# A change to a kernel

A Trainium2 kernel in raw Bass. Each change is traced through the code before it is run; then its result is given, and at the end why.

## The inputs

From the reference program:

~~~python
kernel_name = 'mk_seq_preln_d1_jaxref_r8_117a78'
~~~

The reference program's inputs, by name, type and shape:

~~~text
L0_attn_x: float32 [4, 512, 128]
L0_attn_ln_gamma: float32 [128]
L0_attn_ln_beta: float32 [128]
L0_attn_in_proj_w: float32 [512, 128]
L0_attn_conv_w: float32 [256, 4]
L0_attn_conv_b: float32 [256]
L0_attn_x_proj_w: float32 [40, 256]
L0_attn_dt_proj_w: float32 [256, 8]
L0_attn_dt_proj_b: float32 [256]
L0_attn_A_log: float32 [256, 16]
L0_attn_D: float32 [256]
L0_attn_out_proj_w: float32 [128, 256]
L0_ffn_centroids: float32 [8, 128]
L0_ffn_ln_g: float32 [8, 128]
L0_ffn_ln_b: float32 [8, 128]
L0_ffn_w1: float32 [8, 512, 128]
L0_ffn_b1: float32 [8, 512]
L0_ffn_w2: float32 [8, 128, 512]
L0_ffn_b2: float32 [8, 128]
~~~

## The kernel

This version passes the check below. Parts that the changes do not touch are left out, as marked.

~~~python
from contextlib import ExitStack
import concourse.bass as bass
from concourse import mybir
ALU = mybir.AluOpType
ACT = mybir.ActivationFunctionType
AX = mybir.AxisListType
F32 = mybir.dt.float32
BF16 = mybir.dt.bfloat16
EPS = 1e-5
P = 128
def build(nc, x, ln_gamma, ln_beta, in_proj_w, conv_w, conv_b, x_proj_w, dt_proj_w, dt_proj_b, A_log, D,
          out_proj_w, centroids, ln_g, ln_b, w1, b1, w2, b2, out):
    B, L, DM = x.shape
    DI, NS = A_log.shape
    R = dt_proj_w.shape[1]
    K = conv_w.shape[1]
    E, F, _ = w1.shape
    TB = L // P
    NC = DI // P
    NF = F // P
    BC = 2 * NS
    PADL = K - 1
    EXPERTS = 8
    SCATTERS = 6
    LAG = 2
    AHEAD = 3
    GROUPS = (tuple(range(B - 1)), (B - 1,))
    NG = len(GROUPS)
    NT = [len(g) * TB + E - 1 for g in GROUPS]
    ROUNDS = [len(g) * TB for g in GROUPS]
    FIRST = [sum(NT[:g]) for g in range(NG + 1)]
# ... lines 32 to 38 left out
    with ctx:
        def sb(name, shape, dt=F32):
            return ctx.enter_context(nc.sbuf_tensor(name, shape, dt))
        def ps(name, shape, dt=F32):
            return ctx.enter_context(nc.psum_tensor(name, shape, dt))
        def sem(name):
            return ctx.enter_context(nc.semaphore(name))
# ... lines 46 to 55 left out
        ident = sb("ident", [P, P])
# ... lines 57 to 59 left out
        Aneg = sb("Aneg", [P, NC, NS])
        winT = sb("winT", [P, NC, K, P])
        wzT = sb("wzT", [P, DI])
        xpT = sb("xpT", [P, NC, 3 * BC + R])
        dtwT = sb("dtwT", [P, NC, P])
        woT = sb("woT", [P, NC, DM])
        w1T = w1_raw[:, :, :].rearrange("p (e j) d -> p e (j d)", e=E)
        w2T = w2_raw[:, :, :].rearrange("p e (j d) -> p e j d", j=NF)
        lnb_diag = sb("lnb_diag", [P, E, E])
        b1_split = sb("b1_split", [E, 3, F], BF16)
        b1_rows = sb("b1_rows", [3, E, F], BF16)
        ones16 = sb("ones16", [P, P], BF16)
        before32 = sb("before32", [P, P])
        before = sb("before", [P, P], BF16)
# ... lines 74 to 87 left out
        xres = [sb(f"xres{i}", [P, TB, DM]) for i in range(2)]
        hT = sb("hT", [P, PADL + L])
        room = sb("room", [P, 5, NC, L])
        u, uD, av, ww, lw = (room[:, i] for i in range(5))
# ... lines 92 to 148 left out
        hh = sb("hh", [P, NF, P])
        b1_sb = hh[0:E, :, :].rearrange("p j s -> p (j s)")
        b1_rest = hn[0:E, :]
        yg = xe
        res = base
# ... lines 154 to 156 left out
        psF = [ps(f"psF{i}", [P, 512]) for i in range(2)]
        psU = ps("psU", [P, 512])
        psD = ps("psD", [P, 512])
        x_tiles = [nc.dram_tensor(f"x_tiles{g}", [NT[g] * P, DM], F32).ap() for g in range(NG)]
        y_tiles = [nc.dram_tensor(f"y_tiles{g}", [NT[g] * P, DM], F32).ap() for g in range(NG)]
        b1_turn = nc.dram_tensor("b1_turn", [E, 3, F], BF16).ap()
        CHUNKS = [[(lo, min(lo + 4, NT[g])) for lo in range(0, NT[g], 4)] for g in range(NG)]
        S = {}
        for name in """vec_in win_in convw_in xp_in dtw_in wo_in alog_in b2_in w1_in w2_in
                ident_ok pick_ok pads_ok firstw_ok vecT_mm vec_ok tap_ok win_mm win_ok small_mm small_ok
                aexp_ok aneg_ok w1_mm w1_ok w2_mm w2_ok diag_ok b1_mm b1_split_ok b1_turn_in b1_rows_in w1g_ok b1_in
                ones_ok before_ok consts_ok zero_ok tiles_zero rank_ok
                hot16_ok rank_mm slot_ok te_ok xsT_mm xsT_ok up_mm relu_ok hh_mm hh_ok down_mm ys_ok gate_ok
                stat_ok xh_ok xres_ok hT_mm hT_ok conv_mm u_ok uD_ok z_mm zs_ok xp_mm rest_ok parts_ok
                dtlow_ok dt_mm av_ok rv_ok zz_ok ww_ok lw_ok nc_ok tv_ok dt_ok dtu_ok
                Bb_mm dBu_ok Cb_mm Cb_ok dA_ok h_ok hC_ok sum_mm
                yz_ok yzT_mm yzT_ok op_mm x1_ok nr_ok xe_ok base_ok xeT_mm xeT_ok aff_mm mx_ok gex_ok hot_ok
                hotT_mm hotT_ok b2_mm b2_ok res_ok
                vv_ok y_ok vv2_ok y2_ok lny_ok dve_chain""".split():
            S[name] = sem(name)
        x_in = [sem(f"x_in{b}") for b in range(B)]
        stored = [sem(f"stored{b}") for b in range(B)]
        scattered = [sem(f"scattered{g}") for g in range(NG)]
        y_stored = [sem(f"y_stored{g}") for g in range(NG)]
        gathered = [sem(f"gathered{b}") for b in range(B)]
        xs_in = [[sem(f"xs_in{g}_{i}") for i in range(len(CHUNKS[g]))] for g in range(NG)]
        def col(name, i=0):
            return vec[:, rows[name] + i:rows[name] + i + 1]
        FRONT = (("front_moments", 0), ("front_root", 1), ("front_norm", 2), ("front_turn", 3), ("front_conv0", 4),
                 ("front_conv1", 5), ("front_z", 6), ("front_silu", 6), ("front_xproj", 7), ("front_uD", 8),
                 ("front_low", 8), ("front_parts", 9), ("front_dt", 9), ("front_abs", 9), ("front_exp", 10),
                 ("front_rounding", 11), ("front_sub", 11), ("front_log", 11), ("front_add", 12),
                 ("front_dtu", 14), ("front_res", 15))
        TAIL = (("tail_turn", 0), ("tail_proj", 1), ("tail_moments", 2), ("tail_root", 3), ("tail_norm", 4),
                ("tail_xeT", 5), ("tail_base", 6), ("tail_aff", 6), ("tail_choose", 6), ("tail_gate", 7),
                ("tail_rank", 7), ("tail_hot", 7), ("tail_bias", 8))
        TAIL_SOON = (("tail_turn", 0), ("tail_proj", 1), ("tail_moments", 1), ("tail_root", 2), ("tail_norm", 2),
                     ("tail_xeT", 3), ("tail_base", 3), ("tail_aff", 4), ("tail_choose", 4), ("tail_gate", 5),
                     ("tail_rank", 5), ("tail_hot", 6), ("tail_bias", 7))
        LAST = 140
        agenda = [[] for _ in range(LAST + 1)]
        for b in range(1, B):
            for name, at in FRONT:
                agenda[NS * (b - 1) + at].append((name, b))
        routed = []
        for b in range(B):
            begin = NS * (b + 1) + (10 if b < B - 2 else 3 if b < B - 1 else 1)
            for name, at in TAIL if b < B - 2 else TAIL_SOON:
                agenda[begin + at].append((name, b))
                if name == "tail_rank":
                    for g in range(NG):
                        if b == GROUPS[g][-1]:
                            agenda[begin + at].append(("route", g))
                            blocks = [(b2, j) for b2 in GROUPS[g] for j in range(TB)]
                            for i, block_ in enumerate(blocks):
                                agenda[begin + at + i // SCATTERS].append(("scatter", block_))
                            routed.append(begin + at + (len(blocks) - 1) // SCATTERS)
                            agenda[routed[g]].append(("load_tiles", g))
        for e in range(E):
            agenda[EXPERTS + e].append(("turn_expert", e))
            agenda[EXPERTS + E + e // 3].append(("b1_shift", e))
            agenda[EXPERTS + E + 4 + e].append(("gamma_w1", e))
        agenda[EXPERTS + E + 3].append(("split_b1", 0))
        at = 0
        done = []
        for g in range(NG):
            begin, at = at, max(at, routed[g] + 2)
            for m in range(FIRST[g], FIRST[g + 1] + 1):
                if g and at == begin and m == FIRST[g]:
                    continue
                last = m == FIRST[g + 1]
                up = m if not last or g + 1 < NG and routed[g + 1] + 2 <= at else None
                agenda[at].insert(0 if at > NS * B else len(agenda[at]),
                                  ("tile", (up, m - 1 if m > FIRST[g] else None, at > NS * B)))
                at += 1
            done.append(at)
# ... lines 233 to 238 left out
        def first_late(d):
            return d == min(s[1][1] for a in agenda for s in a if s[0] == "tile" and s[1][2] and s[1][1] is not None)
        def steps(n, have):
            for name, i in agenda[n]:
                if name in have:
                    have[name](i)
        block = ctx.enter_context(nc.Block())
        @block.sync
        def _(sp_):
            def load_x(b):
                if b >= 2:
                    sp_.wait_ge(S["xh_ok"], b - 1)
                    sp_.wait_ge(S["xres_ok"], b - 1)
                sp_.dma_start(xt[b % 2][:, :, :], x[b].rearrange("(j p) d -> p j d", p=P)).then_inc(x_in[b], 16)
# ... lines 253 to 258 left out
            for name, v in (("ln_g", ln_g), ("ln_b", ln_b), ("cent", centroids)):
                sp_.dma_start(vec_rows[rows[name]:rows[name] + E, :], v).then_inc(S["vec_in"], 16)
            sp_.dma_start(b1_sb[:, :], b1).then_inc(S["b1_in"], 16)
            load_x(1)
            for e in range(E):
# ... lines 264 to 271 left out
            load_x(2)
            sp_.wait_ge(S["b1_split_ok"], 3)
            sp_.dma_start(b1_turn, b1_split[:, :, :]).then_inc(S["b1_turn_in"], 16)
            sp_.wait_ge(S["b1_turn_in"], 16)
            sp_.dma_start(b1_rows[:, :, :], b1_turn.rearrange("e i f -> i e f")).then_inc(S["b1_rows_in"], 16)
            load_x(3)
            def load_tiles(g):
                sp_.wait_ge(scattered[g], 16 * TB * len(GROUPS[g]))
                if g:
                    sp_.wait_ge(S["hC_ok"], B * NS)
                for (lo, hi), xs_ok in zip(CHUNKS[g], xs_in[g]):
                    sp_.dma_start(xs[g][:, lo:hi, :], x_tiles[g][lo * P:hi * P, :].rearrange("(i p) d -> p i d", p=P))\
                       .then_inc(xs_ok, 16)
            def store_tiles(g):
                for lo, hi in CHUNKS[g]:
                    sp_.wait_ge(S["ys_ok"], FIRST[g] + hi)
                    sp_.dma_start(y_tiles[g][lo * P:hi * P, :].rearrange("(i p) d -> p i d", p=P), ys[g][:, lo:hi, :])\
                       .then_inc(y_stored[g], 16)
# ... lines 290 to 293 left out
        def _(pe):
            def turn_weights_0():
                pe.wait_ge(S["ident_ok"], 2)
                pe.wait_ge(S["vec_in"], 16 * 8)
                pe.transpose(psF[0][:, 0:n_rows], vec_rows[:, :], ident[0:n_rows, 0:n_rows])\
                  .then_inc(S["vecT_mm"], 1)
                for c in range(NC):
                    pe.wait_ge(S["tap_ok"], K * (c + 1))
                    bank = (psU, psD)[c]
                    for k in range(K):
                        t = pe.transpose(bank[:, k * P:(k + 1) * P], win_tap[:, c, k, :], ident[:, :])
                    t.then_inc(S["win_mm"], 1)
                for c in range(NC):
                    t = pe.transpose(psF[1][:, c * P:(c + 1) * P], win_raw[:, NC + c, :], ident[:, :])
                t.then_inc(S["win_mm"], 1)
                pe.wait_ge(S["xp_in"], 16)
                pe.wait_ge(S["dtw_in"], 16)
                pe.wait_ge(S["wo_in"], 16)
                pe.wait_ge(S["vec_ok"], 1)
                pe.wait_ge(S["win_ok"], 1)
                for c in range(NC):
                    pe.transpose(psF[0][:, c * 64:c * 64 + R + BC], xp_raw[:, c * P:(c + 1) * P],
                                 ident[0:R + BC, 0:R + BC])
                    pe.transpose(psU[0:R, c * P:(c + 1) * P], dtw_raw[:, c, :], ident[:, :])
                for c in range(NC):
                    t = pe.transpose(psF[0][:, 128 + c * P:128 + (c + 1) * P], wo_raw[:, c * P:(c + 1) * P],
                                     ident[:, :])
                t.then_inc(S["small_mm"], 1)
            def turn_expert(e):
                pe.wait_ge(S["w1_in"], 16 * E)
                pe.wait_ge(S["w2_in"], 16 * E)
                if e == 0:
                    pe.wait_ge(S["u_ok"], 2 * 2)
                else:
                    pe.wait_ge(S["w1_ok"], e)
                for j in range(NF):
                    t = pe.transpose(psU[:, j * P:(j + 1) * P], w1_raw[:, e * NF + j, :], ident[:, :])
                t.then_inc(S["w1_mm"], 1)
                if e:
                    pe.wait_ge(S["w2_ok"], e)
                for j in range(NF):
                    t = pe.transpose(psD[:, j * P:(j + 1) * P], w2_raw[:, e, j * P:(j + 1) * P], ident[:, :])
                t.then_inc(S["w2_mm"], 1)
            def b1_shift(e):
                if e == 0:
                    pe.wait_ge(S["w1_ok"], E)
                    pe.wait_ge(S["diag_ok"], 1)
                    pe.wait_ge(S["b1_in"], 16)
                pe.matmul(psU[0:E, :], lnb_diag[:, e, :], w1T[:, e, :], start=(e == 0), stop=False)
                if e == E - 1:
                    pe.matmul(psU[0:E, :], ident[0:E, 0:E], b1_sb[:, :], start=False, stop=True)\
                      .then_inc(S["b1_mm"], 1)
            def front_turn(b):
                if b == 0:
                    pe.wait_ge(S["small_ok"], 4)
                elif b != 2:
                    pe.wait_ge(S["u_ok"], 2 * b)
                else:
                    pe.wait_ge(S["b1_split_ok"], 3)
                pe.wait_ge(S["xh_ok"], b + 1)
                for j in range(TB):
                    t = pe.transpose(psU[:, j * P:(j + 1) * P], xh[:, j, :], ident[:, :])
                t.then_inc(S["hT_mm"], 1)
            def front_conv(b, c):
                pe.wait_ge(S["hT_ok"], b + 1)
                if c == 0:
                    if b == 0:
                        pe.wait_ge(S["win_ok"], 2)
                        pe.wait_ge(S["pads_ok"], 1)
                    elif b != 2:
                        pe.wait_ge(S["u_ok"], 2 * b)
                    else:
                        pe.wait_ge(S["w2_ok"], E)
                bank = (psD, psU)[c]
                for k in range(K):
                    t = pe.matmul(bank[:, :], winT[:, c, k, :], hT[:, k:k + L], start=(k == 0), stop=(k == K - 1))
                t.then_inc(S["conv_mm"], 1)
            def front_z(b):
                for i in range(2):
                    if b == 0:
                        pe.wait_ge(S["small_ok"], 4)
                    else:
                        pe.wait_ge(S["rv_ok"], 2 * b)
                    if b >= 3:
                        pe.wait_ge(S["b2_ok"], b - 2)
                    for j in range(2):
                        t = pe.matmul(psF[i][:, j * DI:(j + 1) * DI],
                                      hT[:, PADL + (2 * i + j) * P:PADL + (2 * i + j + 1) * P], wzT[:, :],
                                      start=True, stop=True)
                    t.then_inc(S["z_mm"], 1)
            def front_xproj(b):
                pe.wait_ge(S["u_ok"], 2 * b + 2)
                pe.wait_ge(S["zs_ok"], 2 * b + 1)
                for c in range(NC):
                    t = pe.matmul(psF[0][0:3 * BC + R, :], xpT[:, c, :], u[:, c, :], start=(c == 0), stop=(c == NC - 1))
                t.then_inc(S["xp_mm"], 1)
            def front_dt(b):
                pe.wait_ge(S["dtlow_ok"], b + 1)
                pe.wait_ge(S["rest_ok"], b + 1)
                pe.wait_ge(S["zs_ok"], 2 * b + 2)
                for c in range(NC):
                    pe.matmul(psF[c][:, :], dtwT[3 * BC:3 * BC + R, c, :], dtlow[3 * BC:3 * BC + R, :],
                              start=True, stop=True).then_inc(S["dt_mm"], 1)
            def spread_B(n):
                b, s = divmod(n, NS)
                pe.wait_ge(S["parts_ok"], b + 1)
                if n:
                    pe.wait_ge(S["dBu_ok"], n)
                pe.matmul(psB[:, :], pick[:, s:s + 1].broadcast_to([3 * BC, P]), parts[b % 2][:, :], start=True, stop=True)\
                  .then_inc(S["Bb_mm"], 1)
            def spread_C(n):
                b, s = divmod(n, NS)
                if n:
                    pe.wait_ge(S["Cb_ok"], n)
                pe.matmul(psC[:, :], pick[:, NS + s:NS + s + 1].broadcast_to([3 * BC, P]), parts[b % 2][:, :], start=True, stop=True)\
                  .then_inc(S["Cb_mm"], 1)
            def add_up(src, first):
                for j in range(TB):
                    for c in range(NC):
                        t = pe.matmul(psY[:, j, c * P:(c + 1) * P], src[:, c, j * P:(j + 1) * P], ident[:, :],
                                      start=first and j % 2 == 0 and c == 0, stop=True, is_transpose=True,
                                      skip_group_check=True)
                return t
            def sum_state(n):
                b, s = divmod(n, NS)
                if s == 0:
                    if b:
                        pe.wait_ge(S["yz_ok"], b)
                    pe.wait_ge(S["uD_ok"], 2 * b + 2)
                    add_up(uD, True)
                pe.wait_ge(S["hC_ok"], n + 1)
                add_up(hC[n % AHEAD], False).then_inc(S["sum_mm"], 1)
            def tail_turn(b):
                pe.wait_ge(S["yz_ok"], b + 1)
                pe.wait_ge(S["rv_ok"], 2 * min(b + 3, B))
                if b:
                    pe.wait_ge(S["b2_ok"], b)
                for c in range(NC):
                    for j in range(TB):
                        t = pe.transpose(psF[c][:, j * P:(j + 1) * P], yz[:, j, c * P:(c + 1) * P], ident[:, :])
                    t.then_inc(S["yzT_mm"], 1)
            def tail_proj(b):
                pe.wait_ge(S["yzT_ok"], 2 * b + 2)
                for j in range(TB):
                    for c in range(NC):
                        t = pe.matmul(psF[0][:, j * DM:(j + 1) * DM], yzT[:, c, j * P:(j + 1) * P], woT[:, c, :],
                                      start=(c == 0), stop=(c == NC - 1))
                t.then_inc(S["op_mm"], 1)
            def tail_xeT(b):
                pe.wait_ge(S["xe_ok"], b + 1)
                for j in range(TB):
                    t = pe.transpose(psF[1][:, j * P:(j + 1) * P], xe[b][:, j, :], ident[:, :])
                t.then_inc(S["xeT_mm"], 1)
            def tail_aff(b):
                pe.wait_ge(S["xeT_ok"], b + 1)
                pe.wait_ge(S["x1_ok"], b + 1)
                for j in range(TB):
                    t = pe.matmul(psF[0][:, j * E:(j + 1) * E], xeT[:, j * P:(j + 1) * P],
                                  vec[:, rows["cent"]:rows["cent"] + E], start=True, stop=True)
                t.then_inc(S["aff_mm"], 1)
            def tail_rank(b):
                pe.wait_ge(S["hot16_ok"], b + 1)
                pe.wait_ge(S["ones_ok"], 1)
                pe.wait_ge(S["before_ok"], 3)
                for j in range(TB + 1):
                    for i in range(min(j, TB)):
                        t = pe.matmul(psF[0][:, j * E:(j + 1) * E], ones16[:, :], hot16[:, i, :],
                                      start=(i == 0), stop=(j == TB and i == TB - 1))
                    if j < TB:
                        pe.matmul(psF[0][:, j * E:(j + 1) * E], before[:, :], hot16[:, j, :],
                                  start=(j == 0), stop=True)
                t.then_inc(S["rank_mm"], 1)
            def tail_hot(b):
                pe.wait_ge(S["hot_ok"], b + 1)
                for j in range(TB):
                    t = pe.transpose(psF[1][0:E, j * P:(j + 1) * P], hot[b][:, j, :], ident[:, :])
                t.then_inc(S["hotT_mm"], 1)
            def tail_bias(b):
                pe.wait_ge(S["hotT_ok"], b + 1)
                pe.wait_ge(S["b2_in"], 16)
                pe.wait_ge(S["rank_ok"], b + 1)
                for j in range(TB):
                    t = pe.matmul(psF[0][:, j * DM:(j + 1) * DM], hotT[:, j * P:(j + 1) * P], b2_sb[:, :],
                                  start=True, stop=True)
                t.then_inc(S["b2_mm"], 1)
            expert = {}
            def take(m, late):
                g = 0 if m < FIRST[1] else 1
                i = m - FIRST[g]
                if i == 0:
# ... lines 484 to 495 left out
                elif m:
                    pe.wait_ge(S["relu_ok"], m)
                bank = psC if late else psU
                pe.transpose(bank[:, 0:P], xs[g][:, i, :], ident[:, :]).then_inc(S["xsT_mm"], 1)
                expert[m] = pe.value_load(te[g][0:1, i:i + 1], min_val=0, max_val=E - 1)
            def tile(step):
# ... lines 502 to 504 left out
                if d is not None:
                    pe.wait_ge(S["relu_ok"], d + 1)
                    if late:
                        pe.wait_ge(S["hh_ok"], d)
                    if d and (not late or first_late(d)):
                        pe.wait_ge(S["ys_ok"], d)
                    for j in range(NF):
                        t = pe.transpose(psD[:, j * P:(j + 1) * P], hn[:, j * P:(j + 1) * P], ident[:, :])
                    t.then_inc(S["hh_mm"], 1)
                if m is not None:
                    pe.wait_ge(S["xsT_ok"], m + 1)
                    if late:
                        pe.wait_ge(S["relu_ok"], m)
                    pe.matmul(psU[:, :], ones16[0:3, :], b1_rows[:, bass.ds(expert[m], 1), :],
                              start=True, stop=False)
                    pe.matmul(psU[:, :], xsT[:, :], w1T[:, bass.ds(expert[m], 1), :], start=False, stop=True)\
                      .then_inc(S["up_mm"], 1)
                if d is not None:
                    pe.wait_ge(S["hh_ok"], d + 1)
                    if late:
                        pe.wait_ge(S["dBu_ok"], B * NS)
                        pe.wait_ge(S["ys_ok"], d)
                    bank = psB if late else psD
                    for j in range(NF):
                        t = pe.matmul(bank[:, 0:DM], hh[:, j, :], w2T[:, bass.ds(expert[d], 1), j, :],
                                      start=(j == 0), stop=(j == NF - 1))
                    t.then_inc(S["down_mm"], 1)
            have = dict(tail_turn=tail_turn, tail_proj=tail_proj, tail_xeT=tail_xeT, tail_aff=tail_aff,
                        tail_rank=tail_rank, tail_hot=tail_hot, tail_bias=tail_bias, tile=tile, turn_expert=turn_expert,
                        b1_shift=b1_shift, front_turn=front_turn,
                        front_conv0=lambda b: front_conv(b, 0), front_conv1=lambda b: front_conv(b, 1), front_z=front_z, front_xproj=front_xproj, front_dt=front_dt)
            turn_weights_0()
            front_turn(0)
            front_conv(0, 0)
            front_conv(0, 1)
            front_z(0)
            front_xproj(0)
            front_dt(0)
            spread_B(0)
            spread_C(0)
            for n in range(LAST + 1):
                if n + 1 < B * NS:
                    spread_B(n + 1)
                if LAG <= n < B * NS and n % NS != LAG:
                    sum_state(n - LAG)
                if n + 1 < B * NS:
                    spread_C(n + 1)
                if n == B * NS:
                    for i in range(n - LAG, n):
                        sum_state(i)
                steps(n, have)
                if n < B * NS and n % NS == LAG:
                    sum_state(n - LAG)
        @block.scalar
        def _(act):
            for dst, src, name in (
                    (win_raw[:, :, :], in_proj_w.rearrange("(j p) d -> p j d", p=P), "win_in"),
                    (convw[:, :, :], conv_w.rearrange("(c p) k -> p c k", p=P), "convw_in"),
                    (xp_raw[:, :], x_proj_w, "xp_in"),
                    (dtw_raw[:, :, :], dt_proj_w.rearrange("(c p) r -> p c r", p=P), "dtw_in"),
                    (wo_raw[:, :], out_proj_w, "wo_in"),
                    (alog[:, :, :], A_log.rearrange("(c p) s -> p c s", p=P), "alog_in"),
                    (b2_sb[:, :], b2, "b2_in")):
                act.dma_start(dst, src).then_inc(S[name], 16)
            def weights_0():
# ... lines 570 to 574 left out
                for c in range(NC):
                    act.wait_ge(S["win_mm"], c + 1)
                    act.activation(winT[:, c, :, :].rearrange("p k e -> p (k e)"), (psU, psD)[c][:, :], ACT.Copy)\
                       .then_inc(S["win_ok"], 1)
                act.wait_ge(S["win_mm"], 3)
                act.activation(wzT[:, :], psF[1][:, 0:DI], ACT.Copy).then_inc(S["win_ok"], 1)
            def expert_weights(e):
                act.wait_ge(S["w1_mm"], e + 1)
                act.activation(w1T[:, e, :], psU[:, :], ACT.Copy).then_inc(S["w1_ok"], 1)
                act.wait_ge(S["w2_mm"], e + 1)
                act.activation(w2T[:, e, :, :].rearrange("p j d -> p (j d)"), psD[:, :], ACT.Copy)\
                   .then_inc(S["w2_ok"], 1)
            roots = [0]
            def root(v2, ln, y, v_ok, y_ok, b):
                act.wait_ge(v_ok, b + 1)
                roots[0] += 1
                act.activation(ln[:, :, :], v2[:, :, :], ACT.Ln).then_inc(S["lny_ok"], 1)
                act.wait_ge(S["lny_ok"], roots[0])
                act.activation(y[:, :, :], ln[:, :, :], ACT.Exp, scale=-0.5).then_inc(y_ok, 1)
            def front_root(b):
                root(vv, lny[0], yy, S["vv_ok"], S["y_ok"], b)
            def tail_root(b):
                root(vv2, lny[1], yy2, S["vv2_ok"], S["y2_ok"], b)
            def front_res(b):
                act.wait_ge(S["stat_ok"], b + 1)
                if b >= 2:
                    act.wait_ge(S["x1_ok"], b - 1)
                for j in range(TB):
                    t = act.activation(xres[b % 2][:, j, :], xt[b % 2][:, j, :], ACT.Identity,
                                       bias=sc2[:, j:j + 1], scale=sc1[:, j:j + 1])
                t.then_inc(S["xres_ok"], 1)
            def front_hT(b):
                act.wait_ge(S["hT_mm"], b + 1)
                if b == 0:
                    act.wait_ge(S["vec_ok"], 1)
                else:
                    act.wait_ge(S["z_mm"], 2 * b)
                act.activation(hT[:, PADL:], psU[:, :], ACT.Identity, bias=col("beta"), scale=col("gamma"))\
                   .then_inc(S["hT_ok"], 1)
            def front_silu(b):
                act.preload_act_table_set("silu_and_others")
                if b:
                    act.wait_ge(S["dtu_ok"], b)
                for c in range(NC):
                    act.wait_ge(S["conv_mm"], 2 * b + c + 1)
                    act.activation(u[:, c, :], (psD, psU)[c][:, :], ACT.Silu, bias=col("conv_b", c))\
                       .then_inc(S["u_ok"], 1)
                if b >= 2:
# ... lines 623 to 627 left out
                act.preload_act_table_set("natural_log_exp_and_others")
            def front_uD(b):
                if b:
                    act.wait_ge(S["sum_mm"], (b - 1) * NS + 1)
                act.wait_ge(S["u_ok"], 2 * b + 2)
                for c in range(NC):
                    act.activation(uD[:, c, :], u[:, c, :], ACT.Copy, scale=col("D", c))\
                       .then_inc(S["uD_ok"], 1)
            def front_abs(b):
                if b:
                    act.wait_ge(S["tv_ok"], b)
                if b >= 2:
                    act.wait_ge(S["dA_ok"], 2 * (b - 1) * NS)
                for c in range(NC):
                    act.wait_ge(S["dt_mm"], 2 * b + c + 1)
                    act.activation(av[:, c, :], psF[c][:, :], ACT.Abs, bias=col("dt_b", c)).then_inc(S["av_ok"], 1)
                    act.activation(dt[b % 2][:, c, :], psF[c][:, :], ACT.Relu, bias=col("dt_b", c))\
                       .then_inc(S["rv_ok"], 1)
            def front_exp(b):
                if b:
                    act.wait_ge(S["lw_ok"], b)
                act.wait_ge(S["av_ok"], 2 * b + 2)
                act.activation(zz[:, :, :], av[:, :, :], ACT.Exp, scale=-1.0).then_inc(S["zz_ok"], 1)
                act.wait_ge(S["zz_ok"], b + 1)
                act.wait_ge(S["parts_ok"], b + 1)
                act.activation(ww[:, :, :], zz[:, :, :], ACT.Copy, bias=1.0).then_inc(S["ww_ok"], 1)
            def front_log(b):
                if b:
                    act.wait_ge(S["dt_ok"], b)
                act.wait_ge(S["ww_ok"], b + 1)
                act.preload_act_table_set("natural_log")
                act.activation(lw[:, :, :], ww[:, :, :], ACT.Ln).then_inc(S["lw_ok"], 1)
                act.preload_act_table_set("natural_log_exp_and_others")
            def decay(n):
                b, s = divmod(n, NS)
                if s == 0:
                    act.wait_ge(S["dt_ok"], b + 1)
                if n == 0:
                    act.wait_ge(S["aneg_ok"], 1)
                if n >= AHEAD:
                    act.wait_ge(S["h_ok"], 2 * (n - AHEAD + 1))
                for c in range(NC):
                    act.activation(dA[n % AHEAD][:, c, :], dt[b % 2][:, c, :], ACT.Exp, scale=Aneg[:, c, s:s + 1])\
                       .then_inc(S["dA_ok"], 1)
            def copy_C(n):
                act.wait_ge(S["Cb_mm"], n + 1)
                if n >= AHEAD:
                    act.wait_ge(S["hC_ok"], n - AHEAD + 1)
                act.activation(Cb[n % AHEAD][:, :], psC[:, :], ACT.Copy).then_inc(S["Cb_ok"], 1)
            def tail_yzT(b):
                if b:
                    act.wait_ge(S["op_mm"], b)
                for c in range(NC):
                    act.wait_ge(S["yzT_mm"], 2 * b + c + 1)
                    act.activation(yzT[:, c, :], psF[c][:, :], ACT.Copy).then_inc(S["yzT_ok"], 1)
            def tail_xeT(b):
                act.wait_ge(S["xeT_mm"], b + 1)
                if b:
                    act.wait_ge(S["aff_mm"], b)
                act.activation(xeT[:, :], psF[1][:, :], ACT.Copy).then_inc(S["xeT_ok"], 1)
            def tail_base(b):
                act.wait_ge(S["nr_ok"], b + 1)
                act.wait_ge(S["x1_ok"], b + 1)
                for j in range(TB):
                    t = act.activation(base[b][:, j, :], x1[:, j, :], ACT.Identity, bias=nr[:, 1, j:j + 1],
                                       scale=nr[:, 0, j:j + 1])
                t.then_inc(S["base_ok"], 1)
            def tail_gate(b):
                act.wait_ge(S["mx_ok"], b + 1)
                act.activation(gex[:, :], mx[:, :], ACT.Exp, scale=-1.0).then_inc(S["gex_ok"], 1)
            def tail_hotT(b):
                act.wait_ge(S["hotT_mm"], b + 1)
                if b:
                    act.wait_ge(S["b2_mm"], b)
                act.activation(hotT[:, :], psF[1][0:E, :], ACT.Copy).then_inc(S["hotT_ok"], 1)
            def tile(step):
                m, d, late = step
                if m is not None:
                    act.wait_ge(S["xsT_mm"], m + 1)
                    if m:
                        act.wait_ge(S["up_mm"], m)
                    act.activation(xsT[:, :], (psC if late else psU)[:, 0:P], ACT.Copy).then_inc(S["xsT_ok"], 1)
                if d is not None and late:
                    act.wait_ge(S["hh_mm"], d + 1)
                    act.wait_ge(S["down_mm"], d)
                    act.activation(hh[:, :, :].rearrange("p j s -> p (j s)"), psD[:, :], ACT.Copy)\
                       .then_inc(S["hh_ok"], 1)
                if m is not None:
                    act.wait_ge(S["up_mm"], m + 1)
                    if m:
                        act.wait_ge(S["hh_mm"], m)
                    act.activation(hn[:, :], psU[:, :], ACT.Relu).then_inc(S["relu_ok"], 1)
                if d is not None:
                    g = 0 if d < FIRST[1] else 1
                    act.wait_ge(S["down_mm"], d + 1)
                    if g:
                        act.wait_ge(S["sum_mm"], B * NS)
                    act.activation(ys[g][:, d - FIRST[g], :], (psB if late else psD)[:, 0:DM], ACT.Copy).then_inc(S["ys_ok"], 1)
            def store(b):
                act.wait_ge(S["res_ok"], b + 1)
                act.dma_start(out[b].rearrange("(j p) d -> p j d", p=P), res[b][:, :, :]).then_inc(stored[b], 16)
            have = dict(tail_turn=tail_yzT, tail_root=tail_root, tail_xeT=tail_xeT, tail_base=tail_base,
                        tail_gate=tail_gate, tail_hot=tail_hotT, tile=tile, store=store, turn_expert=expert_weights,
                        front_root=front_root, front_res=front_res, front_turn=front_hT,
                        front_silu=front_silu, front_abs=front_abs, front_exp=front_exp,
                        front_log=front_log, front_uD=front_uD)
            weights_0()
            front_root(0)
            front_res(0)
            front_hT(0)
            front_silu(0)
            front_abs(0)
            front_exp(0)
            front_log(0)
            front_uD(0)
            decay(0)
            copy_C(0)
# ... lines 745 to 754 left out
        def _(dve):
            chain = [0]
            def link(t):
                chain[0] += 1
                t.then_inc(S["dve_chain"], 1)
                dve.wait_ge(S["dve_chain"], chain[0])
            def weights_0():
                dve.memset(hT[:, 0:PADL], 0.0).then_inc(S["pads_ok"], 1)
                for e in range(E):
                    t = dve.memset(firstw[:, :, e:e + 1], float(E - e))
# ... lines 765 to 772 left out
                dve.memset(ones16[:, :], 1.0).then_inc(S["ones_ok"], 1)
                link(dve.memset(lnb_diag[:, :, :], 0.0))
                dve.wait_ge(S["win_in"], 16)
                dve.wait_ge(S["convw_in"], 16)
                for c in range(NC):
                    for k in range(K):
                        dve.tensor_scalar(win_tap[:, c, k, :], win_raw[:, c, :], convw[:, c, k:k + 1], None, ALU.mult)\
                           .then_inc(S["tap_ok"], 1)
                dve.wait_ge(S["vec_ok"], 1)
                dve.tensor_copy(lnb_diag[:, :, :].rearrange("p a b -> p (a b)")[:, 0:E * E:E + 1],
                                vec[:, rows["ln_b"]:rows["ln_b"] + E]).then_inc(S["diag_ok"], 1)
                dve.wait_ge(S["aexp_ok"], 1)
                dve.tensor_scalar(Aneg[:, :, :], Aneg[:, :, :], -1.0, None, ALU.mult).then_inc(S["aneg_ok"], 1)
            def weights_1():
                dve.wait_ge(S["pick_ok"], 1 + 3)
                dve.tensor_copy(pick[:, :], pick32[:, :])\
                   .then_inc(S["pick_ok"], 1)
                dve.wait_ge(S["before_ok"], 2)
                dve.tensor_copy(before[:, :], before32[:, :]).then_inc(S["before_ok"], 1)
                dve.wait_ge(S["small_mm"], 1)
                xp = psF[0][:, 0:NC * 64].rearrange("p (c r) -> p c r", c=NC)
                for i in range(3):
                    t = dve.tensor_copy(xpT[:, :, i * BC:(i + 1) * BC], xp[:, :, R:R + BC])
                t.then_inc(S["small_ok"], 1)
                dve.tensor_copy(xpT[:, :, 3 * BC:3 * BC + R], xp[:, :, 0:R]).then_inc(S["small_ok"], 1)
                dve.tensor_copy(dtwT[3 * BC:3 * BC + R, :, :].rearrange("p c d -> p (c d)"), psU[0:R, 0:NC * P])\
                   .then_inc(S["small_ok"], 1)
                dve.tensor_copy(woT[:, :, :].rearrange("p c d -> p (c d)"), psF[0][:, 128:128 + NC * P])\
                   .then_inc(S["small_ok"], 1)
            def split_b1(_):
                dve.wait_ge(S["b1_mm"], 1)
                dve.tensor_copy(b1_split[:, 0, :], psU[0:E, :]).then_inc(S["b1_split_ok"], 1)
                dve.wait_ge(S["b1_split_ok"], 1)
                link(dve.tensor_tensor(b1_rest[:, :], psU[0:E, :], b1_split[:, 0, :], ALU.subtract))
                dve.tensor_copy(b1_split[:, 1, :], b1_rest[:, :]).then_inc(S["b1_split_ok"], 1)
                dve.wait_ge(S["b1_split_ok"], 2)
                link(dve.tensor_tensor(b1_rest[:, :], b1_rest[:, :], b1_split[:, 1, :], ALU.subtract))
                dve.tensor_copy(b1_split[:, 2, :], b1_rest[:, :]).then_inc(S["b1_split_ok"], 1)
            def gamma_w1(e):
                dve.tensor_scalar(w1T[:, e, :], w1T[:, e, :], col("ln_g", e), None, ALU.mult)\
                   .then_inc(S["w1g_ok"], 1)
            def moments(src, st, m, v2, ok):
                for j in range(TB):
                    t = dve.bn_stats(st[:, j, :], src[:, j, :])
                link(t)
                for j in range(TB):
                    t = dve.bn_aggr(m[:, j, :], st[:, j, :])
                link(t)
                link(dve.tensor_scalar(v2[:, 0, :], m[:, :, 1], EPS, None, ALU.add))
                dve.scalar_tensor_tensor(out=v2[:, 1, :], in0=v2[:, 0, :], scalar=EPS, in1=m[:, :, 1],
                                         op0=ALU.mult, op1=ALU.add).then_inc(ok, 1)
            def newton(v2, y, r2):
                link(dve.tensor_tensor(r2[:, :, :], y[:, :, :], y[:, :, :], ALU.mult))
                link(dve.tensor_tensor(r2[:, :, :], r2[:, :, :], v2[:, :, :], ALU.mult))
                link(dve.tensor_scalar(r2[:, :, :], r2[:, :, :], -0.5, 1.5, ALU.mult, ALU.add))
                link(dve.tensor_tensor(r2[:, :, :], r2[:, :, :], y[:, :, :], ALU.mult))
            def front_moments(b):
                dve.wait_ge(x_in[b], 16)
                moments(xt[b % 2], bst, mv, vv, S["vv_ok"])
            def front_norm(b):
                dve.wait_ge(S["y_ok"], b + 1)
                newton(vv, yy, rs)
# ... lines 835 to 840 left out
                for j in range(TB):
                    t = dve.tensor_scalar(xh[:, j, :], xt[b % 2][:, j, :], mv[:, j, 0:1], rs[:, 1, j:j + 1],
                                          ALU.subtract, ALU.mult)
                t.then_inc(S["xh_ok"], 1)
            def front_low(b):
                dve.wait_ge(S["xp_mm"], b + 1)
                if b:
# ... lines 848 to 853 left out
                link(dve.tensor_copy(parts[b % 2][:, :], psF[0][0:3 * BC, :]))
                dve.tensor_tensor(rest[:, :], psF[0][0:3 * BC, :], parts[b % 2][:, :], ALU.subtract)\
                   .then_inc(S["rest_ok"], 1)
            def front_parts(b):
                pt = parts[b % 2]
                dve.wait_ge(S["rest_ok"], b + 1)
                dve.tensor_copy(pt[BC:2 * BC, :], rest[BC:2 * BC, :])
                link(dve.tensor_copy(pt[2 * BC:3 * BC, :], rest[2 * BC:3 * BC, :]))
                link(dve.tensor_tensor(rest[2 * BC:3 * BC, :], rest[2 * BC:3 * BC, :], pt[2 * BC:3 * BC, :],
                                       ALU.subtract))
                dve.tensor_copy(pt[2 * BC:3 * BC, :], rest[2 * BC:3 * BC, :]).then_inc(S["parts_ok"], 1)
            def front_rounding(b):
                dve.wait_ge(S["ww_ok"], b + 1)
                dve.scalar_tensor_tensor(out=zz[:, :, :].rearrange("p c t -> p (c t)"),
                                         in0=ww[:, :, :].rearrange("p c t -> p (c t)"), scalar=-1.0,
                                         in1=zz[:, :, :].rearrange("p c t -> p (c t)"), op0=ALU.add, op1=ALU.subtract)\
                   .then_inc(S["nc_ok"], 1)
            def inject(n):
                b, s = divmod(n, NS)
                if s == 0:
                    dve.wait_ge(S["dtu_ok"], b + 1)
                dve.wait_ge(S["Bb_mm"], n + 1)
                if n >= 2:
                    dve.wait_ge(S["h_ok"], 2 * (n - 1))
                dve.tensor_tensor(dBu[n % 2][:, :, :], dtu[b % 2][:, :, :],
                                  psB[:, :].unsqueeze(1).broadcast_to([P, NC, L]), ALU.mult).then_inc(S["dBu_ok"], 1)
            def scan(n):
                dve.wait_ge(S["dBu_ok"], n + 1)
                if n >= AHEAD:
                    dve.wait_ge(S["hC_ok"], n - AHEAD + 1)
                for c in range(NC):
                    dve.wait_ge(S["dA_ok"], 2 * n + c + 1)
                    dve.tensor_tensor_scan(hs[n % AHEAD][:, c, :], dA[n % AHEAD][:, c, :], dBu[n % 2][:, c, :], 0.0,
                                           ALU.mult, ALU.add).then_inc(S["h_ok"], 1)
            def tail_yz(b):
                dve.wait_ge(S["sum_mm"], (b + 1) * NS)
                if b:
                    dve.wait_ge(S["yzT_mm"], 2 * b)
                for i in range(2):
                    t = dve.tensor_tensor(yz[:, 2 * i:2 * i + 2, :], psY[:, 2 * i:2 * i + 2, :],
                                          zs[b % 2][:, 2 * i:2 * i + 2, :], ALU.mult)
                t.then_inc(S["yz_ok"], 1)
            def tail_x1(b):
                dve.wait_ge(S["op_mm"], b + 1)
                dve.wait_ge(S["xres_ok"], b + 1)
                if b:
                    dve.wait_ge(S["base_ok"], b)
                if b:
                    dve.wait_ge(S["xe_ok"], b)
                dve.tensor_tensor(x1[:, :, :].rearrange("p j d -> p (j d)"), psF[0][:, :],
                                  xres[b % 2][:, :, :].rearrange("p j d -> p (j d)"), ALU.add).then_inc(S["x1_ok"], 1)
                dve.wait_ge(S["x1_ok"], b + 1)
                moments(x1, bst2, mv2, vv2, S["vv2_ok"])
            def tail_norm(b):
# ... lines 908 to 916 left out
                for j in range(TB):
                    t = dve.tensor_scalar(xe[b][:, j, :], x1[:, j, :], mv2[:, j, 0:1], rs2[:, 1, j:j + 1],
                                          ALU.subtract, ALU.mult)
                t.then_inc(S["xe_ok"], 1)
            def tail_choose(b):
# ... lines 922 to 938 left out
            def tail_gate(b):
                dve.wait_ge(S["gex_ok"], b + 1)
                g = gate[b]
                link(dve.tensor_scalar(g[:, :], gex[:, :], 1.0, None, ALU.add))
                dve.reciprocal(g[:, :], g[:, :]).then_inc(S["gate_ok"], 1)
# ... lines 944 to 978 left out
            def tail_b2(b):
                dve.wait_ge(S["b2_mm"], b + 1)
                dve.wait_ge(S["base_ok"], b + 1)
                dve.wait_ge(S["gate_ok"], b + 1)
                for j in range(TB):
                    t = dve.scalar_tensor_tensor(out=base[b][:, j, :], in0=psF[0][:, j * DM:(j + 1) * DM],
                                                 scalar=gate[b][:, j:j + 1], in1=base[b][:, j, :],
                                                 op0=ALU.mult, op1=ALU.add)
                t.then_inc(S["b2_ok"], 1)
            def tile(step):
                _, d, late = step
                if d is not None and not late:
                    dve.wait_ge(S["hh_mm"], d + 1)
                    if d:
                        dve.wait_ge(S["down_mm"], d)
                    dve.tensor_copy(hh[:, :, :].rearrange("p j s -> p (j s)"), psD[:, :]).then_inc(S["hh_ok"], 1)
            def finish(b):
                dve.wait_ge(gathered[b], 16 * TB)
                dve.wait_ge(S["b2_ok"], b + 1)
                for j in range(TB):
                    t = dve.scalar_tensor_tensor(out=res[b][:, j, :], in0=yg[b][:, j, :],
                                                 scalar=gate[b][:, j:j + 1], in1=base[b][:, j, :],
                                                 op0=ALU.mult, op1=ALU.add)
                t.then_inc(S["res_ok"], 1)
# ... lines 1003 to 1026 left out
        def _(pool):
            pool.memset(ident[:, :], 0.0).then_inc(S["ident_ok"], 1)
            pool.memset(pick32[:, :], 0.0).then_inc(S["pick_ok"], 1)
            pool.wait_ge(S["ident_ok"], 1)
# ... lines 1031 to 1040 left out
            flat = "p c t -> p (c t)"
            def front_sub(b):
                pool.wait_ge(S["nc_ok"], b + 1)
                pool.wait_ge(S["rv_ok"], 2 * b + 2)
                pool.tensor_tensor(dt[b % 2][:, :, :].rearrange(flat), dt[b % 2][:, :, :].rearrange(flat),
                                   zz[:, :, :].rearrange(flat), ALU.subtract).then_inc(S["tv_ok"], 1)
            def front_add(b):
                pool.wait_ge(S["tv_ok"], b + 1)
                pool.wait_ge(S["lw_ok"], b + 1)
                pool.tensor_tensor(dt[b % 2][:, :, :].rearrange(flat), dt[b % 2][:, :, :].rearrange(flat),
                                   lw[:, :, :].rearrange(flat), ALU.add).then_inc(S["dt_ok"], 1)
            def front_dtu(b):
                pool.wait_ge(S["dt_ok"], b + 1)
                pool.wait_ge(S["u_ok"], 2 * b + 2)
                if b >= 2:
                    pool.wait_ge(S["dBu_ok"], (b - 1) * NS)
                pool.tensor_tensor(dtu[b % 2][:, :, :].rearrange(flat), dt[b % 2][:, :, :].rearrange(flat),
                                   u[:, :, :].rearrange(flat), ALU.mult).then_inc(S["dtu_ok"], 1)
            def read_out(n):
                pool.wait_ge(S["Cb_ok"], n + 1)
                pool.wait_ge(S["h_ok"], 2 * n + 2)
                if n >= AHEAD:
                    pool.wait_ge(S["sum_mm"], n - AHEAD + 1)
                pool.tensor_tensor(hC[n % AHEAD][:, :, :], hs[n % AHEAD][:, :, :],
                                   Cb[n % AHEAD][:, :].unsqueeze(1).broadcast_to([P, NC, L]), ALU.mult)\
                    .then_inc(S["hC_ok"], 1)
# ... lines 1067 to 1077 left out
            def gather(b):
                g = [b in group for group in GROUPS].index(True)
                pool.wait_ge(y_stored[g], 16 * len(CHUNKS[g]))
                pool.wait_ge(scattered[g], 16 * TB * len(GROUPS[g]))
                for j in range(TB):
                    pool.indirect_dma_start(
                        out=yg[b][:, j, :], out_offset=None, in_=y_tiles[g],
                        in_offset=bass.IndirectOffsetOnAxis(ap=slot[b][:, j:j + 1], axis=0))\
                        .then_inc(gathered[b], 16)
# ... lines 1087 to 1095 left out
_INS = ['L0_attn_x', 'L0_attn_ln_gamma', 'L0_attn_ln_beta', 'L0_attn_in_proj_w', 'L0_attn_conv_w', 'L0_attn_conv_b',
# ... lines 1097 to 1099 left out
_OUTS = [((4, 512, 128), 'float32')]
def kernel(**inputs):
# ... lines 1102 to 1107 left out
    for name in _INS:
        a = _np.ascontiguousarray(inputs[name])
        arrays[f"in_{name}_dram"] = a
        args.append(nc.dram_tensor(f"in_{name}_dram", a.shape, _mybir.dt.from_np(a.dtype), kind="ExternalInput").ap())
    for i, (shape, dtype) in enumerate(_OUTS):
        dt = _mybir.dt.from_np(_np.dtype(dtype))
        args.append(nc.dram_tensor(f"out_{i}_dram", shape, dt, kind="ExternalOutput").ap())
# ... lines 1115 to 1119 left out
~~~

## The check

Each version is built for the chip and then run in the instruction-level simulator with its race detector on. The run must end, and the outputs must be finite and agree with the reference within bounds. A version can fail by a data race, a semaphore race, a deadlock, NaN or inf, wrong values, a read of memory that it has not written, or a refusal by the build. The simulator fills memory that was never written with NaN and refuses most reads of bytes that still belong to an earlier tile. The race detector takes semaphore waits and drains, with what follows from them, as order. Queue order serves between TensorE's matmuls and transposes, except in the row-tile case below; on another engine it does not order a compute instruction's write after an earlier compute instruction's read, whatever the distance. It also counts as data races, when nothing orders them, two engines on one PSUM bank and 32-partition quadrant, reads included; two matmuls from different row tiles of one tiling mode into one bank and quadrant; and two Pool instructions in which different Q7 cores both read or both write the same 16 partitions, the cores being counted from each operand's start partition. A wait on an engine's compute instruction covers its earlier compute instructions. Most reads of SBUF or PSUM bytes last written under another tensor's name are refused, padding included.

## Change 1, to the kernel above

~~~diff
--- before.py
+++ after.py
@@ -182,11 +182,11 @@
         xs_in = [[sem(f"xs_in{g}_{i}") for i in range(len(CHUNKS[g]))] for g in range(NG)]
         def col(name, i=0):
             return vec[:, rows[name] + i:rows[name] + i + 1]
-        FRONT = (("front_moments", 0), ("front_root", 1), ("front_norm", 2), ("front_turn", 3), ("front_conv0", 4),
-                 ("front_conv1", 5), ("front_z", 6), ("front_silu", 6), ("front_xproj", 7), ("front_uD", 8),
-                 ("front_low", 8), ("front_parts", 9), ("front_dt", 9), ("front_abs", 9), ("front_exp", 10),
-                 ("front_rounding", 11), ("front_sub", 11), ("front_log", 11), ("front_add", 12),
-                 ("front_dtu", 14), ("front_res", 15))
+        FRONT = (("front_moments", 0), ("front_root", 0), ("front_norm", 1), ("front_turn", 2), ("front_conv0", 3),
+                 ("front_conv1", 4), ("front_conv2", 5), ("front_conv3", 6), ("front_z", 7), ("front_silu", 7),
+                 ("front_xproj", 8), ("front_uD", 9), ("front_low", 9), ("front_parts", 10), ("front_dt", 10),
+                 ("front_abs", 10), ("front_exp", 11), ("front_rounding", 12), ("front_sub", 12),
+                 ("front_log", 12), ("front_add", 13), ("front_dtu", 14), ("front_res", 15))
         TAIL = (("tail_turn", 0), ("tail_proj", 1), ("tail_moments", 2), ("tail_root", 3), ("tail_norm", 4),
                 ("tail_xeT", 5), ("tail_base", 6), ("tail_aff", 6), ("tail_choose", 6), ("tail_gate", 7),
                 ("tail_rank", 7), ("tail_hot", 7), ("tail_bias", 8))
@@ -200,7 +200,7 @@
                 agenda[NS * (b - 1) + at].append((name, b))
         routed = []
         for b in range(B):
-            begin = NS * (b + 1) + (10 if b < B - 2 else 3 if b < B - 1 else 1)
+            begin = NS * (b + 1) + (11 if b < B - 2 else 3 if b < B - 1 else 1)
             for name, at in TAIL if b < B - 2 else TAIL_SOON:
                 agenda[begin + at].append((name, b))
                 if name == "tail_rank":
@@ -337,11 +337,12 @@
             def b1_shift(e):
                 if e == 0:
                     pe.wait_ge(S["w1_ok"], E)
+                    pe.wait_ge(S["rv_ok"], 2 * 2)
                     pe.wait_ge(S["diag_ok"], 1)
                     pe.wait_ge(S["b1_in"], 16)
-                pe.matmul(psU[0:E, :], lnb_diag[:, e, :], w1T[:, e, :], start=(e == 0), stop=False)
+                pe.matmul(psF[1][0:E, :], lnb_diag[:, e, :], w1T[:, e, :], start=(e == 0), stop=False)
                 if e == E - 1:
-                    pe.matmul(psU[0:E, :], ident[0:E, 0:E], b1_sb[:, :], start=False, stop=True)\
+                    pe.matmul(psF[1][0:E, :], ident[0:E, 0:E], b1_sb[:, :], start=False, stop=True)\
                       .then_inc(S["b1_mm"], 1)
             def front_turn(b):
                 if b == 0:
@@ -349,14 +350,15 @@
                 elif b != 2:
                     pe.wait_ge(S["u_ok"], 2 * b)
                 else:
-                    pe.wait_ge(S["b1_split_ok"], 3)
+                    pe.wait_ge(S["w1_ok"], E)
                 pe.wait_ge(S["xh_ok"], b + 1)
                 for j in range(TB):
                     t = pe.transpose(psU[:, j * P:(j + 1) * P], xh[:, j, :], ident[:, :])
                 t.then_inc(S["hT_mm"], 1)
-            def front_conv(b, c):
-                pe.wait_ge(S["hT_ok"], b + 1)
-                if c == 0:
+            def front_conv(b, c, half):
+                if half == 0:
+                    pe.wait_ge(S["hT_ok"], b + 1)
+                if c == half == 0:
                     if b == 0:
                         pe.wait_ge(S["win_ok"], 2)
                         pe.wait_ge(S["pads_ok"], 1)
@@ -364,16 +366,19 @@
                         pe.wait_ge(S["u_ok"], 2 * b)
                     else:
                         pe.wait_ge(S["w2_ok"], E)
-                bank = (psD, psU)[c]
-                for k in range(K):
-                    t = pe.matmul(bank[:, :], winT[:, c, k, :], hT[:, k:k + L], start=(k == 0), stop=(k == K - 1))
-                t.then_inc(S["conv_mm"], 1)
+                for k in range(half * K // 2, (half + 1) * K // 2):
+                    t = pe.matmul((psD, psU)[c][:, :], winT[:, c, k, :], hT[:, k:k + L],
+                                  start=(k == 0), stop=(k == K - 1))
+                if half:
+                    t.then_inc(S["conv_mm"], 1)
             def front_z(b):
                 for i in range(2):
                     if b == 0:
                         pe.wait_ge(S["small_ok"], 4)
                     else:
                         pe.wait_ge(S["rv_ok"], 2 * b)
+                    if b == 2 and i:
+                        pe.wait_ge(S["b1_split_ok"], 3)
                     if b >= 3:
                         pe.wait_ge(S["b2_ok"], b - 2)
                     for j in range(2):
@@ -532,11 +537,14 @@
             have = dict(tail_turn=tail_turn, tail_proj=tail_proj, tail_xeT=tail_xeT, tail_aff=tail_aff,
                         tail_rank=tail_rank, tail_hot=tail_hot, tail_bias=tail_bias, tile=tile, turn_expert=turn_expert,
                         b1_shift=b1_shift, front_turn=front_turn,
-                        front_conv0=lambda b: front_conv(b, 0), front_conv1=lambda b: front_conv(b, 1), front_z=front_z, front_xproj=front_xproj, front_dt=front_dt)
+                        front_conv0=lambda b: front_conv(b, 0, 0), front_conv1=lambda b: front_conv(b, 0, 1),
+                        front_conv2=lambda b: front_conv(b, 1, 0), front_conv3=lambda b: front_conv(b, 1, 1),
+                        front_z=front_z, front_xproj=front_xproj, front_dt=front_dt)
             turn_weights_0()
             front_turn(0)
-            front_conv(0, 0)
-            front_conv(0, 1)
+            for c in range(NC):
+                front_conv(0, c, 0)
+                front_conv(0, c, 1)
             front_z(0)
             front_xproj(0)
             front_dt(0)
@@ -801,9 +809,9 @@
                    .then_inc(S["small_ok"], 1)
             def split_b1(_):
                 dve.wait_ge(S["b1_mm"], 1)
-                dve.tensor_copy(b1_split[:, 0, :], psU[0:E, :]).then_inc(S["b1_split_ok"], 1)
+                dve.tensor_copy(b1_split[:, 0, :], psF[1][0:E, :]).then_inc(S["b1_split_ok"], 1)
                 dve.wait_ge(S["b1_split_ok"], 1)
-                link(dve.tensor_tensor(b1_rest[:, :], psU[0:E, :], b1_split[:, 0, :], ALU.subtract))
+                link(dve.tensor_tensor(b1_rest[:, :], psF[1][0:E, :], b1_split[:, 0, :], ALU.subtract))
                 dve.tensor_copy(b1_split[:, 1, :], b1_rest[:, :]).then_inc(S["b1_split_ok"], 1)
                 dve.wait_ge(S["b1_split_ok"], 2)
                 link(dve.tensor_tensor(b1_rest[:, :], b1_rest[:, :], b1_split[:, 1, :], ALU.subtract))
~~~

### Trace

1. Hunks in order.
 - `FRONT`: each convolution is now four steps. moments/root sit at 0, norm 1, turn 2, conv0..3 at 3..6, z/silu 7, xproj 8, uD/low 9, parts/dt/abs 10, exp 11, rounding/sub/log 12, add 13, dtu 14, res 15.
 - `begin`: tails of b=0,1 start one step later (offset 11, was 10).
 - `b1_shift`: output moves from psU to psF[1], with a new wait `rv_ok` >= 4.
 - `front_turn`: for b=2 the wait becomes `w1_ok` >= E, was `b1_split_ok` >= 3.
 - `front_conv`: split in halves over k; banks psD and psU; `conv_mm` only after half 1.
 - `front_z`: for b=2, i=1 there is a new wait `b1_split_ok` >= 3.
 - PE table and prologue: four names, and a loop over c.
 - `split_b1`: reads psF[1] instead of psU.

2. Sizes. `_OUTS` gives B=4, L=512, DM=128. The printed banks give NC=2, DI=256, F=512 (NF=4), K=4. NS=16 and E=8 fit the slots: b1_shift at 16+e//3 (16, 17, 18), split_b1 at 19, gamma_w1 at 20..27, turn_expert at 8..15. Fronts have bases 0, 16, 32. Tails begin at 27, 43, 51, 65.

3. Conv halves. `range(half * K // 2, (half + 1) * K // 2)` is 0,1 for half 0 and 4//2=2 to 8//2=4, so 2,3, for half 1. start is at k=0 and stop at k=3. The lambdas give (0,0), (0,1), (1,0), (1,1), so c=0 finishes before c=1 starts. `conv_mm` still rises twice per block, c=0 first, matching ACT's `2 * b + c + 1`. The prologue loop runs the same four.

4. Can another matmul clear the open group's bits in psD or psU between halves? For b=1 the halves are at 3,4 (psD) and 5,6 (psU); turn_expert starts at 8. For b=2 they are at 19..22; experts ended at 15 and b1_shift no longer uses psU. For b=3 they are at 35..38, and tiles start near 59. Between the halves PE issues spread_B/C and sum_state into psB, psC, psY, and for b=3 also tail_bias(0) at 35 into psF[0]. Nothing touches the open bank.

5. Waits of the split conv. Half 0 of each c waits `hT_ok` b+1; half 1 follows on the same TensorE queue. psD for c=0: `u_ok` 2b for b=1,3, `w2_ok` E for b=2. psU for c=1: its last reader is front_hT(b), which `hT_ok` covers. hT is overwritten only after `act.wait_ge(S["z_mm"], 2 * b)`, and the z matmuls come after all conv halves. Closed.

6. psF[1] for the bias shift. Who used it last before step 16? z(1) at 7, dt(1) at 10, then ACT's Abs and Relu from psF[1]. The Relu of c=1, b=1 brings `rv_ok` to 4, and the new wait is `rv_ok` >= 4, covering ACT's earlier reads too. tail_turn(0), the next ordinary tail user, is at 27. So psF[1] is free from 16 until z(2) at 23.

7. After the shift: DVE waits `b1_mm` 1, reads psF[1] twice, and raises `b1_split_ok` to 3 with the third copy. z(2) writes psF[1] only at i=1, which waits for 3. i=0 writes psF[0], untouched by b1. The writes at 16, 17, 18 form one group with `start=(e == 0)`; no other psF[1] matmul comes between, since the front's steps 18..22 use psU and psD. The final `ident[0:E, 0:E]` matmul has the operand shapes it had in psU. psF[1] is [P, 512] F32, as psU is, so the output fits one bank. Closed.

8. The removed wait in front_turn(2). psU's last readers are now the eight `w1T` copies; `w1_ok` E covers them. front_turn(2) at 18 precedes b1_shift(6), (7) in that slot, in another bank. What else did `b1_split_ok` order? b1_rest lives in hn, which ACT's Relu later overwrites. PE now waits for 3 in z(2), and ACT's later waits on PE carry that. hh held b1_sb: DVE waited on `b1_mm` before any hh write. gamma_w1 follows split_b1 on DVE, which waited for `b1_mm`, so w1T is not scaled under the shift's reads.

9. moments and root in one slot: is there a cycle? ACT step 16 waits `vv_ok` 3 from DVE step 16. ACT and DVE loop bodies are left out. The earlier version had DVE split_b1 at 19, then PE front_turn(2) at 19, then ACT front_hT(2) at 19, a same-slot DVE to ACT dependency that completes. Under that same loop shape, moments has only `x_in[2]` as its own wait. load_x(2) needs `xh_ok` 1 and `xres_ok` 1, both from the prologue. load_x(3) needs `b1_split_ok` 3 (step 19) and counts of 2 (step 15), before 32. Front_norm is partly left out; its printed wait `y_ok` b+1 is met by root one slot earlier.

10. vv, mv, bst reuse. vv(b) is overwritten after DVE passed `y_ok` for b-1, so Ln has read it. The `link` after bn_stats orders mv's write after the old norm reads. `roots` counts in ACT trace order, and so does `lny_ok`. front_norm(b) at base+1 still follows front_res(b-1) at the previous 15.

11. Middle front. dt at 10 waits low at 9; abs waits dt; exp at 11 waits parts at 10; rounding, sub, log at 12 wait exp; add at 13 waits log; dtu at 14 waits `dt_ok`. Each producer's slot is no later than its consumer's. turn_expert(0) at 8 waits `u_ok` 4 from silu(1) at 7. Front_silu is partly left out; its visible parts meet these.

12. Tails on psF. Tail 0 at 27 waits `rv_ok` 6, from abs(2) at 26. It ends at 35, before z(3) at 39, which waits `b2_ok` 1. Tail 1 at 43 waits `rv_ok` 8 from abs(3) at 42. front_res(2) at 31 needs `x1_ok` 1 (step 29); front_res(3) at 47 needs 2 (step 45).

13. New overlap: tail_bias(1) at 43+8=51 and tail_turn(2) at 51. Loop order over b appends tail_bias(1) first. PE issues b2_mm, then waits `b2_ok` 2 and `yz_ok` 3. DVE's tail_b2(1) needs b2_mm, `base_ok` 2 (step 49) and `gate_ok` 2 (step 50). The PE wait on a same-slot DVE result has the shape of the former slot 19 wait, and 51 is also 3 mod 16. The hotT(1) read of psF[1] is covered by PE's own `hotT_ok` 2 wait. yz(3) waits `yzT_mm` 6, later. No cycle is seen in printed lines.

14. Forecast: every moved access has a closing wait, and the counts agree. The riskiest new access is the bias accumulation in psF[1] across slots 16..19, closed by `rv_ok` >= 4 in front and `if b == 2 and i: pe.wait_ge(S["b1_split_ok"], 3)` behind. The remaining doubt is the left-out ACT and DVE loop bodies around same-slot waits. A pass is expected.

Verdict before the run: it passes the check (chance of passing: 86 in 100).

### Result

The version passed the check.

## Why change 1 passed

A near version deadlocked:

~~~text
DeadlockException: Deadlock detected!
simulate(): machine quiescent with 5 timeline(s) still parked — deadlock:
  Core 0: DVE waits for PE, PE waits for DVE.
  Core 0: DVE is stuck at I-4733 (EventSemaphore, just before kernel.py:883): Bb_mm (Sem177) is 20 and must be >= 21. PE I-603 (Matmult, kernel.py:404) would add 1, but comes 26 instructions after I-574, where PE is stuck; 43 more instructions would add to it.
  Core 0: PE is stuck at I-574 (EventSemaphore, just before kernel.py:355): b1_split_ok (Sem129) is 0 and must be >= 3. DVE I-4742 (TensorCopy, kernel.py:809) would add 1, but comes 5 instructions after I-4733, where DVE is stuck; 2 more instructions would add to it.
[cut]
~~~

From that version to this one:

~~~diff
--- before.py
+++ after.py
@@ -338,9 +338,10 @@
                 if e == 0:
                     pe.wait_ge(S["w1_ok"], E)
+                    pe.wait_ge(S["rv_ok"], 2 * 2)
                     pe.wait_ge(S["diag_ok"], 1)
                     pe.wait_ge(S["b1_in"], 16)
-                pe.matmul(psU[0:E, :], lnb_diag[:, e, :], w1T[:, e, :], start=(e == 0), stop=False)
+                pe.matmul(psF[1][0:E, :], lnb_diag[:, e, :], w1T[:, e, :], start=(e == 0), stop=False)
                 if e == E - 1:
-                    pe.matmul(psU[0:E, :], ident[0:E, 0:E], b1_sb[:, :], start=False, stop=True)\
+                    pe.matmul(psF[1][0:E, :], ident[0:E, 0:E], b1_sb[:, :], start=False, stop=True)\
                       .then_inc(S["b1_mm"], 1)
             def front_turn(b):
@@ -350,5 +351,5 @@
                     pe.wait_ge(S["u_ok"], 2 * b)
                 else:
-                    pe.wait_ge(S["b1_split_ok"], 3)
+                    pe.wait_ge(S["w1_ok"], E)
                 pe.wait_ge(S["xh_ok"], b + 1)
                 for j in range(TB):
@@ -377,4 +378,6 @@
                     else:
                         pe.wait_ge(S["rv_ok"], 2 * b)
+                    if b == 2 and i:
+                        pe.wait_ge(S["b1_split_ok"], 3)
                     if b >= 3:
                         pe.wait_ge(S["b2_ok"], b - 2)
@@ -807,7 +810,7 @@
             def split_b1(_):
                 dve.wait_ge(S["b1_mm"], 1)
-                dve.tensor_copy(b1_split[:, 0, :], psU[0:E, :]).then_inc(S["b1_split_ok"], 1)
+                dve.tensor_copy(b1_split[:, 0, :], psF[1][0:E, :]).then_inc(S["b1_split_ok"], 1)
                 dve.wait_ge(S["b1_split_ok"], 1)
-                link(dve.tensor_tensor(b1_rest[:, :], psU[0:E, :], b1_split[:, 0, :], ALU.subtract))
+                link(dve.tensor_tensor(b1_rest[:, :], psF[1][0:E, :], b1_split[:, 0, :], ALU.subtract))
                 dve.tensor_copy(b1_split[:, 1, :], b1_rest[:, :]).then_inc(S["b1_split_ok"], 1)
                 dve.wait_ge(S["b1_split_ok"], 2)
~~~

The weakest place is the b1 bias sum. The change moves `front_turn` to offset 2, so for b=2 it runs at slot 18, while `split_b1` stays at 19.

In the near version that step still held `pe.wait_ge(S["b1_split_ok"], 3)`. `agenda[18]` lists the front before `b1_shift` 6 and 7, so PE parked before issuing the matmul that raises `b1_mm`. The message fits. `Bb_mm` is 20, because slot 18 issued `spread_B(19)`. DVE needs 21 for `inject(20)`, and its first `b1_split_ok` copy comes 5 instructions later. The count stays 0.

The old wait guarded psU. Here the sum sits in psF[1], so `front_turn(2)` needs only `w1_ok` >= E, for the transposes ACT copied out. The wait for 3 moves to `if b == 2 and i:` in `front_z`, slot 23, after the split. `rv_ok` >= 4 keeps the first shift behind ACT's last read of psF[1].

In the kernel before the change, `front_turn(2)` stood at slot 19: all shifts were issued by 18, and `spread_B(20)` came before the wait.

The rule comes from the code and the message: an in-order queue must not wait on a result that depends on its own later instructions.

On a chip. No chip run of this version is shown, and a pass in the simulator leaves that open.

The trace in hindsight. The forecast was right. Steps 6 to 8 decided it: psF[1] is free from slot 16 to 23, `rv_ok` >= 4 guards its front, `b1_split_ok` 3 guards `front_z(2)`, and `w1_ok` covers psU. Step 8 noted that `front_turn(2)` precedes `b1_shift` 6 and 7 in slot 18, but did not say that the old wait would have locked there. Steps 9, 11 and 13 leaned on left-out ACT and DVE loop bodies or on the partly shown `front_norm` and `front_silu`; the pass settles those doubts for the simulator.

To carry over. When a software-pipelined step moves to an earlier slot, recheck each wait it carries: anything on the step's own queue that feeds the awaited producer must still be issued before it.
